# Macaron block kernel: order of layer-norm scaling and normalisation in the VectorE feed-forward steps

A Trainium2 kernel in raw Bass, reviewed for correctness before it was run.

## The reference

~~~python
import numpy as np
import jax
import jax.numpy as jnp
def _softmax(x, axis=-1):
    return jax.nn.softmax(x, axis=axis)
def _gelu(x):
    return jax.nn.gelu(x, approximate=True)
def _silu(x):
    return jax.nn.silu(x)
def _sigmoid(x):
    return jax.nn.sigmoid(x)
def _layernorm(x, axis=-1, eps=1e-05):
    m = jnp.mean(x, axis=axis, keepdims=True)
    v = jnp.var(x, axis=axis, keepdims=True)
    return (x - m) / jnp.sqrt(v + eps)
def _scatter_add(tgt, idx, src, axis=0):
    return tgt.at[idx].add(src)
def _segment_sum(src, seg, n):
    return jax.ops.segment_sum(src, seg, n)
kernel_name = 'mk_macaron_d1_jaxref_r8_198225'
def setup_inputs(seed: int=0):
    np.random.seed(seed)
    _w = jnp.asarray
    def _L0_attn_setup():
        import jax, jax.numpy as jnp
        import numpy as np
        EMBED = 128
        HEADS = 16
        HEAD_DIM = EMBED // HEADS
        key = jax.random.key(seed)
        k1, k2, k3, k4, k5 = jax.random.split(key, 5)
        scale = 1.0 / np.sqrt(EMBED)
        return {'x': jax.random.normal(k1, (4, 256, EMBED), dtype=jnp.float32), 'qkv_w': jax.random.uniform(k2, (3 * EMBED, EMBED), minval=-scale, maxval=scale, dtype=jnp.float32), 'qkv_b': jax.random.uniform(k3, (3 * EMBED,), minval=-scale, maxval=scale, dtype=jnp.float32), 'out_w': jax.random.uniform(k4, (EMBED, EMBED), minval=-scale, maxval=scale, dtype=jnp.float32), 'out_b': jax.random.uniform(k5, (EMBED,), minval=-scale, maxval=scale, dtype=jnp.float32)}
    _L0_attn_in = _L0_attn_setup()
    def _L0_ffn_setup():
        import jax, jax.numpy as jnp
        import numpy as np
        DIM = 128
        HIDDEN = 384
        SCALE = 1.0 / 127.0
        def _dequant(w_int, dtype):
            return w_int.astype(dtype) * jnp.asarray(SCALE, dtype)
        key = jax.random.key(seed)
        k_x, k_g, k_u, k_d = jax.random.split(key, 4)
        x = jax.random.normal(k_x, (4, 256, DIM), dtype=jnp.float32)
        w_gate = jax.random.randint(k_g, (HIDDEN, DIM), -127, 128, dtype=jnp.int32)
        w_up = jax.random.randint(k_u, (HIDDEN, DIM), -127, 128, dtype=jnp.int32)
        w_down = jax.random.randint(k_d, (DIM, HIDDEN), -127, 128, dtype=jnp.int32)
        return {'x': x, 'w_gate': w_gate, 'w_up': w_up, 'w_down': w_down}
    _L0_ffn_in = _L0_ffn_setup()
    _d = {'L0_attn_x': _L0_attn_in['x'], 'L0_attn_qkv_w': _L0_attn_in['qkv_w'], 'L0_attn_qkv_b': _L0_attn_in['qkv_b'], 'L0_attn_out_w': _L0_attn_in['out_w'], 'L0_attn_out_b': _L0_attn_in['out_b'], 'L0_ffn_w_gate': _L0_ffn_in['w_gate'], 'L0_ffn_w_up': _L0_ffn_in['w_up'], 'L0_ffn_w_down': _L0_ffn_in['w_down']}
    _x0 = _d['L0_attn_x']
    _d['L0_attn_x'] = jax.random.normal(jax.random.fold_in(jax.random.key(seed), 1), (4, 1024, 128), dtype=_x0.dtype)
    del _x0
    return _d
def reference(L0_attn_x, L0_attn_qkv_w, L0_attn_qkv_b, L0_attn_out_w, L0_attn_out_b, L0_ffn_w_gate, L0_ffn_w_up, L0_ffn_w_down):
    def _L0_attn_ref(x, qkv_w, qkv_b, out_w, out_b):
        import jax, jax.numpy as jnp
        import numpy as np
        EMBED = 128
        HEADS = 16
        HEAD_DIM = EMBED // HEADS
        b, n, _ = x.shape
        qkv = (jnp.einsum('bne,fe->bnf', x, qkv_w) + qkv_b).reshape(b, n, 3, HEADS, HEAD_DIM)
        q, k, v = (qkv[:, :, 0], qkv[:, :, 1], qkv[:, :, 2])
        scores = jnp.einsum('bnhd,bmhd->bhnm', q, k) / jnp.sqrt(jnp.float32(HEAD_DIM))
        attn = jax.nn.softmax(scores, axis=-1)
        out = jnp.einsum('bhnm,bmhd->bnhd', attn, v).reshape(b, n, EMBED)
        return jnp.einsum('bne,fe->bnf', out, out_w) + out_b
    def _L0_ffn_ref(x, w_gate, w_up, w_down):
        import jax, jax.numpy as jnp
        import numpy as np
        DIM = 128
        HIDDEN = 384
        SCALE = 1.0 / 127.0
        def _dequant(w_int, dtype):
            return w_int.astype(dtype) * jnp.asarray(SCALE, dtype)
        wg = _dequant(w_gate, x.dtype)
        wu = _dequant(w_up, x.dtype)
        wd = _dequant(w_down, x.dtype)
        gate = jnp.einsum('bsd,hd->bsh', x, wg)
        up = jnp.einsum('bsd,hd->bsh', x, wu)
        h = jax.nn.silu(gate) * up
        return jnp.einsum('bsh,dh->bsd', h, wd)
    x = L0_attn_x
    x = x + 0.5 * _L0_ffn_ref(_layernorm(x, axis=-1), L0_ffn_w_gate, L0_ffn_w_up, L0_ffn_w_down)
    x = x + _L0_attn_ref(_layernorm(x, axis=-1), L0_attn_qkv_w, L0_attn_qkv_b, L0_attn_out_w, L0_attn_out_b)
    x = x + 0.5 * _L0_ffn_ref(_layernorm(x, axis=-1), L0_ffn_w_gate, L0_ffn_w_up, L0_ffn_w_down)
    return x
_drawn_inputs = setup_inputs
def setup_inputs(seed=0):
    import zlib
    import numpy as np
    out = dict(_drawn_inputs(seed))
    spreads = {}
    factors = {'L0_attn_qkv_w': 8.0, 'L0_attn_qkv_b': 8.0, 'L0_attn_out_w': 8.0, 'L0_attn_out_b': 64.0}
    for name, (base, spread) in spreads.items():
        noise = np.random.default_rng([zlib.crc32(name.encode()), seed]).standard_normal(out[name].shape)
        drawn = base * np.exp(spread * noise) if base else spread * noise
        out[name] = jnp.asarray(drawn.astype(out[name].dtype))
    for name, factor in factors.items():
        out[name] = (out[name] * factor).astype(out[name].dtype)
    return out
~~~

## The kernel before

This version read memory that it had not written, or went out of bounds:

~~~text
RuntimeError: Attempt to read data for sbuf tensor rstd (id: 9) accessed memory that's uninitialized
~~~

~~~python
from contextlib import ExitStack
import concourse.bass as bass
from concourse import mybir
ALU = mybir.AluOpType
ACT = mybir.ActivationFunctionType
AX = mybir.AxisListType
F32 = mybir.dt.float32
BF16 = mybir.dt.bfloat16
I32 = mybir.dt.int32
P = 128
BATCH, SEQ, DIM = 4, 1024, 128
HEADS = 16
DH = DIM // HEADS
HID = 384
SCALE_INT8 = 1.0 / 127.0
SCALE_QK = float(DH) ** -0.5
EPS = 1e-5
ROWS = BATCH * SEQ
TILES = ROWS // P
BLK = 512
BT = BLK // P
NBLK = ROWS // BLK
CH = HID // P
HP = HEADS // 2
PAIRS = BATCH * HP
UQ = 512
KT = SEQ // P
STEPS = KT // 2
PARTS = 3
QK_ROWS = PARTS * PARTS * DH
ALL_ROWS = QK_ROWS + PARTS
NBUF = 3
VW = 32
LOADS = 1 + PARTS
def past(count):
    return not isinstance(count, int) or count > 0
def run_blocks(eng, step, after_first=None, before_last=None):
    step(0, 0, 0)
    if after_first:
        after_first()
    step(1, 1, 0)
    with eng.Fori(1, NBLK // 2 - 1) as i:
        step(2 * i, 0, i)
        step(2 * i + 1, 1, i)
    if before_last:
        before_last()
    step(NBLK - 2, 0, NBLK // 2 - 1)
    step(NBLK - 1, 1, NBLK // 2 - 1)
def run_pairs(eng, step, head, turns=9):
    for p in range(head):
        step(p, p % NBUF, p // NBUF)
    with eng.Fori(0, turns) as i:
        for k in range(head, head + NBUF):
            step(i * NBUF + k, k % NBUF, i + k // NBUF)
    for p in range(head + turns * NBUF, PAIRS):
        step(p, p % NBUF, p // NBUF)
def macaron(nc, x_in, wqkv_t, qk_b, v_b, wo_t, out_b, wg_t, wu_t, wd_t, out):
    with ExitStack() as ctx:
        def sb(name, shape, dt):
            return ctx.enter_context(nc.sbuf_tensor(name, shape, dt))
        def psum(name, shape):
            return ctx.enter_context(nc.psum_tensor(name, shape, F32))
        def sem(name):
            return ctx.enter_context(nc.semaphore(name))
        q_scr = nc.dram_tensor("q_parts_scratch", [PAIRS, PARTS, DH, 2, SEQ], BF16).ap()
        k_scr = nc.dram_tensor("k_parts_scratch", [PAIRS, PARTS, DH, 2, SEQ], BF16).ap()
        x = sb("x", [P, TILES, DIM], F32)
        stats = sb("stats", [P, TILES, 6], F32)
        mean = sb("mean", [P, TILES], F32)
        rstd = sb("rstd", [P, TILES], F32)
        ln_a = sb("ln_a", [P, TILES], F32)
        ln_b = sb("ln_b", [P, TILES], F32)
        ln_d = sb("ln_d", [P, TILES], F32)
        ln_c = sb("ln_c", [P, TILES], F32)
        eps = sb("eps", [P, 1], F32)
        xn = sb("xn", [P, 2, BT, DIM], F32)
        xT = sb("xT", [P, 2, BLK], F32)
        wi = sb("wi", [P, 3, HID], I32)
        w_gate = sb("w_gate", [P, HID], F32)
        w_up = sb("w_up", [P, HID], F32)
        w_down = sb("w_down", [P, CH, DIM], F32)
        w_qkv = sb("w_qkv", [P, 3 * DIM], F32)
        w_out = sb("w_out", [P, DIM], F32)
        b_qk = sb("b_qk", [P, 2], F32)
        b_v = sb("b_v", [P, 1], F32)
        b_out = sb("b_out", [P, DIM], F32)
        ident = sb("ident", [P, P], F32)
        ident_b = sb("ident_b", [P, P], BF16)
        silu = sb("silu", [P, CH, BLK], F32)
        hid = sb("hid", [P, 2, CH, BLK], F32)
        parts = sb("parts", [P, 2, 2, PARTS, BLK], BF16)
        resid = sb("resid", [P, 2, 2, BLK], F32)
        v_all = sb("v_all", [P, PAIRS, KT, 2 * DH], F32)
        v_stage = sb("v_stage", [P, NBUF, KT, 2, VW], F32)
        q_stack = sb("q_stack", [P, NBUF, 2, SEQ], BF16)
        k_stack = sb("k_stack", [P, NBUF, 2, SEQ], BF16)
        probs = sb("probs", [P, 2, 4, UQ], F32)
        nmax = sb("nmax", [P, 2, 2, BT], F32)
        zero = sb("zero", [P, 1], F32)
        m_res = sb("m_res", [P, 2, BT], F32)
        m_parts = sb("m_parts", [P, 2, 2, PARTS, BT], BF16)
        m_rows = sb("m_rows", [2 * PARTS * BT, 2, P], BF16)
        o_sb = sb("o_sb", [P, 256], F32)
        o_inv = sb("o_inv", [P, 2, 4], F32)
        att = sb("att", [P, PAIRS, KT, 2 * DH], F32)
        att_stage = sb("att_stage", [P, 2, BT, DIM], F32)
        attT = sb("attT", [P, 2, BLK], F32)
        ps_a = [psum(f"ps_a{h}", [P, 2, 512]) for h in range(2)]
        ps_b = [psum(f"ps_b{h}", [P, 512]) for h in range(2)]
        ps_o = psum("ps_o", [P, 512])
        ps_m = psum("ps_m", [P, 512])
        gate_bank = [ps_a[0][:, 0, :], ps_a[1][:, 0, :], ps_b[0][:, :]]
        up_bank = [ps_a[0][:, 1, :], ps_a[1][:, 1, :], ps_b[1][:, :]]
        q_bank = [ps_a[0][:, 0, :], ps_a[0][:, 1, :]]
        k_bank = [ps_a[1][:, 0, :], ps_a[1][:, 1, :]]
        v_bank = [ps_b[0][:, :], ps_b[1][:, :]]
        m_psum = ps_m[:, 256:512].bitcast(BF16)[0:2 * PARTS * BT, 0:P]
        o_psum = ps_m[:, 0:256].rearrange("p (b h q c) -> p b h q c", b=2, h=2, q=2)
        x_loaded = [sem(f"x_loaded{i}") for i in range(2)]
        ffn_w_loaded = sem("ffn_w_loaded")
        attn_w_loaded = sem("attn_w_loaded")
        consts_set = sem("consts_set")
        zeroed = sem("zeroed")
        weights_ready = sem("weights_ready")
        stats_done = sem("stats_done")
        ln_chain = sem("ln_chain")
        var_ready = sem("var_ready")
        std_ready = sem("std_ready")
        xn_ready = sem("xn_ready")
        xT_done = sem("xT_done")
        xT_copied = sem("xT_copied")
        gate_done = sem("gate_done")
        up_done = sem("up_done")
        silu_done = sem("silu_done")
        hid_done = sem("hid_done")
        down_done = sem("down_done")
        res_done = sem("res_done")
        q_done = sem("q_done")
        k_done = sem("k_done")
        v_done = sem("v_done")
        v_copied = sem("v_copied")
        hi_done = sem("hi_done")
        resid_done = sem("resid_done")
        q_mid_done = sem("q_mid_done")
        k_mid_done = sem("k_mid_done")
        q_low_done = sem("q_low_done")
        k_low_done = sem("k_low_done")
        stored = [sem(f"stored{i}") for i in range(2)]
        qk_loaded = [sem(f"qk_loaded{i}") for i in range(NBUF)]
        v_staged = sem("v_staged")
        a_ready = sem("a_ready")
        max_done = sem("max_done")
        split_chain = sem("split_chain")
        m_split = sem("m_split")
        misc_ready = sem("misc_ready")
        misc_read = sem("misc_read")
        m_rows_ready = sem("m_rows_ready")
        m_loaded = [sem(f"m_loaded{i}") for i in range(2)]
        s_ready = sem("s_ready")
        exp_done = sem("exp_done")
        pv_done = sem("pv_done")
        o_copied = sem("o_copied")
        inv_done = sem("inv_done")
        bias_added = sem("bias_added")
        staged = sem("staged")
        attT_done = sem("attT_done")
        attT_copied = sem("attT_copied")
        proj_done = sem("proj_done")
        proj_added = sem("proj_added")
        out_stored = sem("out_stored")
        block = ctx.enter_context(nc.Block())
        @block.sync
        def _(sp):
            x_t = x_in.rearrange("(t p) d -> p t d", p=P)
            for b in range(BATCH):
                sp.dma_start(x[:, KT * b:KT * (b + 1), :],
                             x_t[:, KT * b:KT * (b + 1), :]).then_inc(x_loaded[min(b, 1)], 16)
            def store(n, par, b):
                for t, scr, ready in ((0, q_scr, q_low_done), (1, k_scr, k_low_done)):
                    sp.wait_ge(ready, n + 1)
                    for i in range(PARTS):
                        dst = scr[bass.ds(HP * b, HP), i].rearrange("hp d h t -> hp (d h) t")
                        sp.dma_start(dst[:, :, par * BLK:(par + 1) * BLK],
                                     parts[:, par, t, i, :]).then_inc(stored[par], 16)
            def load_stacks(p, c):
                k_parts = k_scr[bass.ds(p, 1)].rearrange("o i d h t -> o (i d) (h t)")
                sp.dma_start(k_stack[0:QK_ROWS, c, :, :],
                             k_parts.broadcast_to((PARTS, PARTS * DH, 2 * SEQ))).then_inc(qk_loaded[c], 16)
                for i in range(PARTS):
                    lo = i * PARTS * DH
                    q_part = q_scr[bass.ds(p, 1), i].rearrange("o d h t -> o d (h t)")
                    sp.dma_start(q_stack[lo:lo + PARTS * DH, c, :, :],
                                 q_part.broadcast_to((PARTS, DH, 2 * SEQ))).then_inc(qk_loaded[c], 16)
            def wait_stored(blocks):
                for par in range(2):
                    sp.wait_ge(stored[par], 16 * 2 * PARTS * blocks // 2)
            store(0, 0, 0)
            store(1, 1, 0)
            wait_stored(2)
            sp.wait_ge(zeroed, 1)
            load_stacks(0, 0)
            with sp.Fori(1, BATCH) as b:
                store(2 * b, 0, b)
                store(2 * b + 1, 1, b)
            wait_stored(NBLK)
            for p in range(1, NBUF):
                load_stacks(p, p)
            def load_max(v, half, c):
                sp.wait_ge(m_rows_ready, v + 1)
                for h in range(2):
                    dst = q_stack[QK_ROWS:ALL_ROWS, c, h, half * UQ:(half + 1) * UQ]
                    lo = h * PARTS * BT
                    sp.dma_start(dst.rearrange("i (t q) -> i t q", t=BT),
                                 m_rows[lo:lo + PARTS * BT, half, :]).then_inc(m_loaded[half], 16)
            load_max(0, 0, 0)
            def pair(p, c, i):
                load_max(2 * p + 1, 1, c)
                if not (isinstance(p, int) and p == PAIRS - 1):
                    load_max(2 * p + 2, 0, (c + 1) % NBUF)
                if not (isinstance(p, int) and p + NBUF >= PAIRS):
                    sp.wait_ge(s_ready, 4 * STEPS * 2 * (p + 1))
                    load_stacks(p + NBUF, c)
            run_pairs(sp, pair, 1)
            out_t = out.rearrange("(t p) d -> p t d", p=P)
            def write(n, par, b):
                sp.wait_ge(res_done, NBLK + n + 1)
                sp.dma_start(out_t[:, bass.ds(BT * n, BT), :],
                             x[:, bass.ds(BT * n, BT), :]).then_inc(out_stored, 16)
            run_blocks(sp, write)
            sp.wait_ge(out_stored, 16 * NBLK)
        @block.gpsimd
        def _(pool):
            pool.memset(ident[:], 0.0).then_inc(split_chain, 1)
            pool.memset(ident_b[:], 0.0).then_inc(split_chain, 1)
            pool.wait_ge(split_chain, 2)
            pool.affine_select(out=ident[:], in_=ident[:], compare_op=ALU.not_equal, fill=1.0, base=0,
                               pattern=[[-1, P]], channel_multiplier=1)
            pool.affine_select(out=ident_b[:], in_=ident_b[:], compare_op=ALU.not_equal, fill=1.0, base=0,
                               pattern=[[-1, P]], channel_multiplier=1).then_inc(consts_set, 1)
            pool.memset(v_stage[:], 0.0).then_inc(split_chain, 1)
            pool.wait_ge(split_chain, 3)
            pool.memset(v_stage[:, :, :, :, DH:DH + 1], 1.0)
            pool.memset(q_stack[:], 0.0)
            pool.memset(zero[:, :], 0.0)
            pool.memset(k_stack[:], 1.0).then_inc(zeroed, 1)
            def split_block(n, par, b):
                pool.wait_ge(resid_done, 2 * n + 2)
                pool.tensor_tensor(parts[:, par, 1, 1, :], resid[:, par, 1, :],
                                   zero[:, :].broadcast_to((P, BLK)), ALU.add).then_inc(k_mid_done, 1)
                pool.wait_ge(k_mid_done, n + 1)
                pool.tensor_tensor(parts[:, par, 1, 2, :], resid[:, par, 1, :], parts[:, par, 1, 1, :],
                                   ALU.subtract).then_inc(k_low_done, 1)
            pool.wait_ge(zeroed, 1)
            run_blocks(pool, split_block)
            def stage_v(p, c):
                if past(p - NBUF + 1):
                    pool.wait_ge(pv_done, 2 * STEPS * (p - NBUF + 1))
                pool.tensor_tensor(v_stage[:, c, :, :, 0:DH],
                                   v_all[:, bass.ds(p, 1), :, :].rearrange("p o k (h d) -> p (o k) h d", h=2),
                                   zero[:, :].unsqueeze(2).unsqueeze(3).broadcast_to((P, KT, 2, DH)),
                                   ALU.add).then_inc(v_staged, 1)
            def split_max(v, half):
                m, hi, mid, low = (nmax[:, half], m_parts[:, half, :, 0, :], m_parts[:, half, :, 1, :],
                                   m_parts[:, half, :, 2, :])
                pool.wait_ge(max_done, 2 * BT * (v + 1))
                if past(v - 1):
                    pool.wait_ge(misc_ready, v - 1)
                z = zero[:, :].unsqueeze(2).broadcast_to((P, 2, BT))
                pool.tensor_tensor(hi, m, z, ALU.add).then_inc(split_chain, 1)
                pool.wait_ge(split_chain, 3 * v + 4)
                pool.tensor_tensor(m_res[:], m, hi, ALU.subtract).then_inc(split_chain, 1)
                pool.wait_ge(split_chain, 3 * v + 5)
                pool.tensor_tensor(mid, m_res[:], z, ALU.add).then_inc(split_chain, 1)
                pool.wait_ge(split_chain, 3 * v + 6)
                pool.tensor_tensor(low, m_res[:], mid, ALU.subtract).then_inc(m_split, 1)
            pool.wait_ge(v_copied, NBLK)
            stage_v(0, 0)
            split_max(0, 0)
            def pair(p, c, i):
                last = isinstance(p, int) and p == PAIRS - 1
                if not last:
                    stage_v(p + 1, (c + 1) % NBUF)
                split_max(2 * p + 1, 1)
                if not last:
                    split_max(2 * p + 2, 0)
            pool.wait_ge(xn_ready, 2 * NBLK)
            pool.wait_ge(attn_w_loaded, 16 * 5)
            pool.tensor_tensor(x[:], x[:], b_out[:, :].unsqueeze(1).broadcast_to((P, TILES, DIM)),
                               ALU.add).then_inc(bias_added, 1)
            run_pairs(pool, pair, 4)
        @block.scalar
        def _(act):
            act.dma_start(wi[:, 0, :], wg_t).then_inc(ffn_w_loaded, 16)
            act.dma_start(wi[:, 1, :], wu_t).then_inc(ffn_w_loaded, 16)
            act.dma_start(wi[:, 2, :].rearrange("p (c d) -> p c d", c=CH),
                          wd_t.rearrange("(c p) d -> p c d", p=P)).then_inc(ffn_w_loaded, 16)
            def load_attention_weights():
                act.dma_start(w_qkv[:, :], wqkv_t).then_inc(attn_w_loaded, 16)
                act.dma_start(w_out[:, :], wo_t).then_inc(attn_w_loaded, 16)
                act.dma_start(b_qk[:, :], qk_b).then_inc(attn_w_loaded, 16)
                act.dma_start(b_v[:, :], v_b.rearrange("(p o) -> p o", o=1)).then_inc(attn_w_loaded, 16)
                act.dma_start(b_out[:, :], out_b.rearrange("(o d) -> o d", o=1)
                              .broadcast_to((P, DIM))).then_inc(attn_w_loaded, 16)
            def std(k, lo, hi):
                act.wait_ge(var_ready, k + 1)
                act.activation(rstd[:, lo:hi], ln_a[:, lo:hi], ACT.Sqrt, bias=eps[:, 0:1]).then_inc(std_ready, 1)
            def copy_xT(L, par):
                act.wait_ge(xT_done, L + 1)
                act.copy(xT[:, par, :], ps_m[:, :]).then_inc(xT_copied, 1)
            def ffn(f0, l0, after_first=None):
                def step(n, par, b):
                    f = f0 + n
                    for c in range(CH):
                        if c == CH - 1 and not (isinstance(n, int) and n == NBLK - 1):
                            copy_xT(l0 + n + 1, 1 - par)
                        act.wait_ge(gate_done, CH * f + c + 1)
                        if past(CH * f + c + 1 - CH):
                            act.wait_ge(hid_done, CH * f + c + 1 - CH)
                        act.activation(silu[:, c, :], gate_bank[c], ACT.Silu).then_inc(silu_done, 1)
                run_blocks(act, step, after_first)
            std(0, 0, KT)
            copy_xT(0, 0)
            load_attention_weights()
            ffn(0, 0, lambda: std(1, KT, TILES))
            std(2, 0, TILES - BT)
            copy_xT(NBLK, 0)
            std(3, TILES - BT, TILES)
            def qkv_step(n, par, b):
                if past(b):
                    act.wait_ge(stored[par], 16 * 2 * PARTS * b)
                for t, bank, done in ((0, q_bank[par], q_done), (1, k_bank[par], k_done)):
                    act.wait_ge(done, n + 1)
                    act.activation(parts[:, par, t, 0, :], bank, ACT.Identity,
                                   bias=b_qk[:, t:t + 1]).then_inc(hi_done, 1)
                if not (isinstance(n, int) and n == NBLK - 1):
                    copy_xT(NBLK + n + 1, 1 - par)
                v_dst = v_all[:, bass.ds(HP * b, HP), par * BT:(par + 1) * BT, :].rearrange("p hp t e -> p t hp e")
                act.wait_ge(v_done, n + 1)
                act.copy(v_dst, v_bank[par].rearrange("p (t hp e) -> p t hp e", t=BT, hp=HP)).then_inc(v_copied, 1)
            act.wait_ge(attn_w_loaded, 16 * 5)
            run_blocks(act, qkv_step)
            def unit(u, half):
                for s in range(STEPS):
                    g = STEPS * u + s
                    for i in range(4):
                        act.wait_ge(s_ready, 4 * g + i + 1)
                        if i == 0 and past(g - 1):
                            act.wait_ge(pv_done, g - 1)
                        act.activation(probs[:, s % 2, i, :], ps_b[i % 2][:, :], ACT.Exp,
                                       scale=SCALE_QK).then_inc(exp_done, 1)
                        if s == 0 and i == 2 and past(u):
                            copy_o(u - 1)
            def copy_o(u):
                act.wait_ge(pv_done, STEPS * (u + 1))
                act.wait_ge(misc_ready, u + 1)
                act.copy(o_sb[:, :], ps_o[:, 0:256]).then_inc(o_copied, 1)
            for half in range(2):
                unit(half, half)
            with act.Fori(1, PAIRS) as p:
                for half in range(2):
                    unit(2 * p + half, half)
            copy_o(2 * PAIRS - 1)
            def proj_step(n, par, b):
                if past(n - 1):
                    act.wait_ge(attT_done, n - 1)
                act.copy(att_stage[:, par, :, :].rearrange("p t (hp e) -> p t hp e", hp=HP),
                         att[:, bass.ds(HP * b, HP), par * BT:(par + 1) * BT, :]
                         .rearrange("p hp t e -> p t hp e")).then_inc(staged, 1)
                act.wait_ge(attT_done, n + 1)
                if past(n - 1):
                    act.wait_ge(proj_done, n - 1)
                act.activation(attT[:, par, :], ps_b[par][:, :], ACT.Identity,
                               bias=b_v[:, 0:1]).then_inc(attT_copied, 1)
            act.wait_ge(misc_read, 2 * PAIRS + 2)
            run_blocks(act, proj_step, before_last=lambda: std(4, 0, TILES - 2 * BT))
            copy_xT(2 * NBLK, 0)
            std(5, TILES - 2 * BT, TILES)
            ffn(NBLK, 2 * NBLK)
        @block.vector
        def _(dve):
            dve.memset(eps[:, :], EPS).then_inc(consts_set, 1)
            chain = [0]
            def link(ins):
                chain[0] += 1
                ins.then_inc(ln_chain, 1)
                dve.wait_ge(ln_chain, chain[0])
            def variance(lo, hi):
                t = slice(lo, hi)
                mean_e, ss_e, mean_o, ss_o = stats[:, t, 1], stats[:, t, 2], stats[:, t, 4], stats[:, t, 5]
                dve.tensor_tensor(ln_c[:, t], ss_e, ss_o, ALU.add)
                dve.tensor_tensor(ln_d[:, t], mean_e, mean_o, ALU.add)
                link(dve.tensor_tensor(ln_a[:, t], mean_e, mean_o, ALU.subtract))
                dve.tensor_scalar(mean[:, t], ln_d[:, t], 0.5, None, ALU.mult)
                link(dve.scalar_tensor_tensor(ln_b[:, t], ln_a[:, t], 0.25, ln_a[:, t], ALU.mult, ALU.mult))
                dve.scalar_tensor_tensor(ln_a[:, t], ln_c[:, t], 1.0 / DIM, ln_b[:, t], ALU.mult,
                                         ALU.add).then_inc(var_ready, 1)
            def inverse(k, lo, hi):
                dve.wait_ge(std_ready, k + 1)
                link(dve.reciprocal(rstd[:, lo:hi], rstd[:, lo:hi]))
            def norm(n, L, par):
                if past(L - 1):
                    dve.wait_ge(xT_done, L - 1)
                for j in range(BT):
                    t = BT * n + j
                    ins = dve.tensor_scalar(xn[:, par, j, :],
                                            x[:, bass.ds(t, 1), :].rearrange("p o d -> p (o d)"),
                                            mean[:, bass.ds(t, 1)], rstd[:, bass.ds(t, 1)],
                                            ALU.subtract, ALU.mult)
                ins.then_inc(xn_ready, 1)
            def block_stats(n):
                for j in range(BT):
                    t = BT * n + j
                    ins = dve.bn_stats(stats[:, bass.ds(t, 1), :].rearrange("p o s -> p (o s)"),
                                       x[:, bass.ds(t, 1), :].rearrange("p o d -> p (o d)"))
                return ins
            def ffn(f0, l0, with_stats):
                def residual(n):
                    f = f0 + n
                    rows = x[:, bass.ds(BT * n, BT), :].rearrange("p t d -> p (t d)")
                    dve.wait_ge(down_done, f + 1)
                    dve.scalar_tensor_tensor(rows, ps_o[:, :], 0.5, rows, ALU.mult, ALU.add).then_inc(res_done, 1)
                    if with_stats:
                        dve.wait_ge(res_done, f + 1)
                        block_stats(n).then_inc(stats_done, 1)
                def step(n, par, b):
                    f = f0 + n
                    if not (isinstance(n, int) and n >= NBLK - 2):
                        norm(n + 2, l0 + n + 2, par)
                    for c in range(CH):
                        dve.wait_ge(silu_done, CH * f + c + 1)
                        dve.wait_ge(up_done, CH * f + c + 1)
                        dve.tensor_tensor(hid[:, par, c, :], up_bank[c], silu[:, c, :],
                                          ALU.mult).then_inc(hid_done, 1)
                        if c == 0 and past(n):
                            residual(n - 1)
                return step, residual
            def x_stats(first, blocks):
                for n in blocks:
                    ins = block_stats(n)
                link(ins)
            dve.wait_ge(x_loaded[0], 16)
            x_stats(0, range(2))
            variance(0, KT)
            dve.wait_ge(ffn_w_loaded, 16 * 3)
            dve.tensor_scalar(w_gate[:, :], wi[:, 0, :], SCALE_INT8, None, ALU.mult)
            dve.tensor_scalar(w_up[:, :], wi[:, 1, :], SCALE_INT8, None, ALU.mult)
            dve.tensor_scalar(w_down[:, :, :].rearrange("p c d -> p (c d)"), wi[:, 2, :], SCALE_INT8, None,
                              ALU.mult).then_inc(weights_ready, 1)
            inverse(0, 0, KT)
            norm(0, 0, 0)
            norm(1, 1, 1)
            dve.wait_ge(x_loaded[1], 16 * (BATCH - 1))
            x_stats(1, range(2, NBLK))
            variance(KT, TILES)
            step, residual = ffn(0, 0, True)
            run_blocks(dve, step, after_first=lambda: inverse(1, KT, TILES))
            dve.wait_ge(stats_done, NBLK - 1)
            variance(0, TILES - BT)
            inverse(2, 0, TILES - BT)
            norm(0, NBLK, 0)
            residual(NBLK - 1)
            dve.wait_ge(stats_done, NBLK)
            variance(TILES - BT, TILES)
            inverse(3, TILES - BT, TILES)
            norm(1, NBLK + 1, 1)
            def qkv_step(n, par, b):
                for t, bank in ((0, q_bank[par]), (1, k_bank[par])):
                    dve.wait_ge(hi_done, 2 * n + t + 1)
                    if t == 1 and past(n - 1):
                        dve.wait_ge(k_low_done, n - 1)
                    dve.scalar_tensor_tensor(resid[:, par, t, :], bank, b_qk[:, t:t + 1],
                                             parts[:, par, t, 0, :], ALU.add,
                                             ALU.subtract).then_inc(resid_done, 1)
                dve.wait_ge(resid_done, 2 * n + 1)
                dve.tensor_copy(parts[:, par, 0, 1, :], resid[:, par, 0, :]).then_inc(q_mid_done, 1)
                dve.wait_ge(q_mid_done, n + 1)
                dve.tensor_tensor(parts[:, par, 0, 2, :], resid[:, par, 0, :], parts[:, par, 0, 1, :],
                                  ALU.subtract).then_inc(q_low_done, 1)
                if not (isinstance(n, int) and n >= NBLK - 2):
                    norm(n + 2, NBLK + n + 2, par)
            dve.wait_ge(attn_w_loaded, 16 * 5)
            run_blocks(dve, qkv_step)
            def maxima(v, half, s):
                if s == 0 and past(v - 1):
                    dve.wait_ge(m_split, v - 1)
                for h in range(2):
                    dve.wait_ge(a_ready, 2 * BT * v + 2 * s + h + 1)
                    dve.tensor_reduce(nmax[:, half, h, s:s + 1], ps_a[h][:, :, :], AX.XY, ALU.max,
                                      negate=True).then_inc(max_done, 1)
            def read_max(r, v, v_pair, v_half):
                dve.wait_ge(misc_ready, r + 1)
                if past(v_pair):
                    dve.wait_ge(m_loaded[v_half], 16 * 2 * v_pair)
                dve.tensor_copy(m_rows[:, v_half, :], m_psum).then_inc(m_rows_ready, 1)
            def read_sums(r):
                dve.wait_ge(misc_ready, r + 1)
                dve.reciprocal(o_inv[:, :, :].rearrange("p b (h q) -> p b h q", h=2),
                               o_psum[:, :, :, :, DH]).then_inc(inv_done, 1)
            def write_rows(w, w_pair, w_half):
                dve.wait_ge(inv_done, w + 1)
                for h in range(2):
                    dst = att[:, bass.ds(w_pair, 1), w_half * BT:(w_half + 1) * BT, h * DH:(h + 1) * DH]
                    ins = dve.tensor_tensor(
                        dst.rearrange("p o (q b) e -> p b (o q) e", b=2), o_psum[:, :, h, :, 0:DH],
                        o_inv[:, :, 2 * h:2 * h + 2].unsqueeze(3).broadcast_to((P, 2, 2, DH)), ALU.mult)
                ins.then_inc(misc_read, 1)
            for s in range(STEPS):
                maxima(0, 0, s)
            maxima(1, 1, 0)
            maxima(1, 1, 1)
            read_max(0, 0, 0, 0)
            dve.wait_ge(m_rows_ready, 1)
            dve.sem_inc(misc_read, 1)
            maxima(1, 1, 2)
            maxima(1, 1, 3)
            def pair(p):
                last = isinstance(p, int) and p == PAIRS - 1
                first = isinstance(p, int) and p == 0
                for half in range(2):
                    u = 2 * p + half
                    before = not (first and half == 0)
                    for s in range(STEPS):
                        if not last:
                            maxima(u + 2, half, s)
                        if s == 1:
                            if not (last and half == 1):
                                read_max(u + 1, u + 1, p + half, 1 - half)
                            if before:
                                read_sums(u + 1)
                            else:
                                dve.wait_ge(m_rows_ready, u + 2)
                                dve.sem_inc(misc_read, 1)
                        if s == 2 and before:
                            write_rows(u - 1, p + half - 1, 1 - half)
            pair(0)
            with dve.Fori(1, PAIRS - 1) as p:
                pair(p)
            pair(PAIRS - 1)
            read_sums(2 * PAIRS + 1)
            write_rows(2 * PAIRS - 1, PAIRS - 1, 1)
            def proj_step(n, par, b):
                rows = x[:, bass.ds(BT * n, BT), :].rearrange("p t d -> p (t d)")
                dve.wait_ge(proj_done, n + 1)
                dve.tensor_tensor(rows, ps_a[par][:, 0, :], rows, ALU.add).then_inc(proj_added, 1)
                dve.wait_ge(proj_added, n + 1)
                block_stats(n).then_inc(stats_done, 1)
            def first_variance():
                dve.wait_ge(stats_done, 2 * NBLK - 2)
                variance(0, TILES - 2 * BT)
            dve.wait_ge(bias_added, 1)
            run_blocks(dve, proj_step, before_last=first_variance)
            inverse(4, 0, TILES - 2 * BT)
            norm(0, 2 * NBLK, 0)
            norm(1, 2 * NBLK + 1, 1)
            dve.wait_ge(stats_done, 2 * NBLK)
            variance(TILES - 2 * BT, TILES)
            inverse(5, TILES - 2 * BT, TILES)
            step, residual = ffn(NBLK, 2 * NBLK, False)
            run_blocks(dve, step)
            residual(NBLK - 1)
        @block.tensor
        def _(pe):
            def transpose_xn(L, par):
                pe.wait_ge(xn_ready, L + 1)
                if past(L):
                    pe.wait_ge(xT_copied, L)
                for j in range(BT):
                    mm = pe.transpose(ps_m[:, j * P:(j + 1) * P], xn[:, par, j, :], ident[:, :])
                mm.then_inc(xT_done, 1)
            def ffn(f0, l0):
                def hidden(n, par, c):
                    f = f0 + n
                    free = CH * f + c + 1 - CH
                    if c == 0:
                        pe.wait_ge(xT_copied, l0 + n + 1)
                    if past(free):
                        pe.wait_ge(silu_done, free)
                    pe.matmul(gate_bank[c], w_gate[:, c * P:(c + 1) * P], xT[:, par, :],
                              start=True, stop=True).then_inc(gate_done, 1)
                    if past(free):
                        pe.wait_ge(hid_done, free)
                    pe.matmul(up_bank[c], w_up[:, c * P:(c + 1) * P], xT[:, par, :],
                              start=True, stop=True).then_inc(up_done, 1)
                def down(n, par):
                    f = f0 + n
                    pe.wait_ge(hid_done, CH * (f + 1))
                    if past(f):
                        pe.wait_ge(res_done, f)
                    for j in range(BT):
                        for c in range(CH):
                            mm = pe.matmul(ps_o[:, j * P:(j + 1) * P], hid[:, par, c, j * P:(j + 1) * P],
                                           w_down[:, c, :], start=(c == 0), stop=(c == CH - 1))
                    mm.then_inc(down_done, 1)
                def step(n, par, b):
                    hidden(n, par, 0)
                    if past(n):
                        down(n - 1, 1 - par)
                    hidden(n, par, 1)
                    if not (isinstance(n, int) and n == NBLK - 1):
                        transpose_xn(l0 + n + 1, 1 - par)
                    hidden(n, par, 2)
                run_blocks(pe, step)
                down(NBLK - 1, 1)
            pe.wait_ge(consts_set, 2)
            transpose_xn(0, 0)
            pe.wait_ge(weights_ready, 1)
            ffn(0, 0)
            transpose_xn(NBLK, 0)
            def qkv_step(n, par, b):
                pe.wait_ge(xT_copied, NBLK + n + 1)
                if past(n - 1):
                    pe.wait_ge(resid_done, 2 * (n - 1))
                pe.matmul(q_bank[par], w_qkv[:, 0:DIM], xT[:, par, :], start=True, stop=True).then_inc(q_done, 1)
                pe.matmul(k_bank[par], w_qkv[:, DIM:2 * DIM], xT[:, par, :],
                          start=True, stop=True).then_inc(k_done, 1)
                if not (isinstance(n, int) and n == NBLK - 1):
                    transpose_xn(NBLK + n + 1, 1 - par)
                if past(n - 1):
                    pe.wait_ge(v_copied, n - 1)
                for j in range(BT):
                    mm = pe.matmul(v_bank[par][:, j * P:(j + 1) * P], xT[:, par, j * P:(j + 1) * P],
                                   w_qkv[:, 2 * DIM:3 * DIM], start=True, stop=True)
                mm.then_inc(v_done, 1)
            pe.wait_ge(attn_w_loaded, 16 * 5)
            run_blocks(pe, qkv_step)
            def scores_a(v, c, half, s, h, kh):
                q0 = half * UQ + s * P
                index = 2 * BT * v + 2 * s + h
                if kh == 0 and past(index - 1):
                    pe.wait_ge(max_done, index - 1)
                mm = pe.matmul(ps_a[h][:, kh, :], q_stack[0:QK_ROWS, c, h, q0:q0 + P],
                               k_stack[0:QK_ROWS, c, h, kh * 512:(kh + 1) * 512], start=True, stop=True)
                if kh == 1:
                    mm.then_inc(a_ready, 1)
            def scores_b(u, c, half, s, i):
                kt, h = 2 * s + i // 2, i % 2
                index = 4 * (STEPS * u + s) + i
                if past(index - 1):
                    pe.wait_ge(exp_done, index - 1)
                pe.matmul(ps_b[h][:, :], k_stack[0:ALL_ROWS, c, h, kt * P:(kt + 1) * P],
                          q_stack[0:ALL_ROWS, c, h, half * UQ:(half + 1) * UQ],
                          start=True, stop=True).then_inc(s_ready, 1)
            def pv(u, p, c, s, k):
                pe.wait_ge(exp_done, 4 * (STEPS * u + s) + 2 * k + 2)
                if s == 0 and k == 0:
                    pe.wait_ge(v_staged, p + 1)
                    if past(u):
                        pe.wait_ge(o_copied, u)
                kt = 2 * s + k
                for h in range(2):
                    for q in range(2):
                        j = 2 * h + q
                        mm = pe.matmul(ps_o[VW * j:VW * (j + 1), 0:256], v_stage[:, c, kt, h, :],
                                       probs[:, s % 2, 2 * k + h, q * 256:(q + 1) * 256],
                                       start=(kt == 0), stop=(kt == KT - 1))
                if k == 1:
                    mm.then_inc(pv_done, 1)
            def shared_round(r, v, v_half, w):
                if past(r):
                    pe.wait_ge(misc_read, r)
                if w is not None:
                    pe.wait_ge(o_copied, w + 1)
                    for b in range(2):
                        mm = pe.transpose(ps_m[:, b * P:(b + 1) * P], o_sb[:, b * P:(b + 1) * P], ident[:, :])
                if v is not None:
                    pe.wait_ge(m_split, v + 1)
                    mm = pe.transpose(m_psum, m_parts[:, v_half].rearrange("p h i t -> p (h i t)"), ident_b[:, :])
                mm.then_inc(misc_ready, 1)
            pe.wait_ge(v_copied, NBLK)
            pe.wait_ge(resid_done, 2 * NBLK)
            for v in range(2):
                if v == 0:
                    pe.wait_ge(qk_loaded[0], 16 * LOADS)
                for s in range(STEPS):
                    if v == 1 and s == 2:
                        shared_round(0, 0, 0, None)
                    for h in range(2):
                        for kh in range(2):
                            scores_a(v, 0, v, s, h, kh)
            def pair(p, c, turn):
                last = isinstance(p, int) and p == PAIRS - 1
                first = isinstance(p, int) and p == 0
                nxt = (c + 1) % NBUF
                for half in range(2):
                    u = 2 * p + half
                    pe.wait_ge(m_loaded[half], 16 * 2 * (p + 1))
                    if half == 0 and not last:
                        pe.wait_ge(qk_loaded[nxt], 16 * LOADS * (turn + (1 if c < NBUF - 1 else 2)))
                    for s in range(STEPS):
                        for i in range(4):
                            if not last:
                                scores_a(u + 2, nxt, half, s, i // 2, i % 2)
                            scores_b(u, c, half, s, i)
                            if i % 2 == 0:
                                if s > 0:
                                    pv(u, p, c, s - 1, i // 2)
                                elif half == 1:
                                    pv(u - 1, p, c, STEPS - 1, i // 2)
                                elif not first:
                                    pv(u - 1, p - 1, (c - 1) % NBUF, STEPS - 1, i // 2)
                        if s == 1:
                            shared_round(u + 1, None if last and half == 1 else u + 1, 1 - half,
                                         None if first and half == 0 else u - 1)
            run_pairs(pe, pair, 4)
            for k in range(2):
                pv(2 * PAIRS - 1, PAIRS - 1, (PAIRS - 1) % NBUF, STEPS - 1, k)
            shared_round(2 * PAIRS + 1, None, None, 2 * PAIRS - 1)
            def transpose_att(n, par):
                pe.wait_ge(staged, n + 1)
                if past(n - 1):
                    pe.wait_ge(attT_copied, n - 1)
                for j in range(BT):
                    mm = pe.transpose(ps_b[par][:, j * P:(j + 1) * P], att_stage[:, par, j, :], ident[:, :])
                mm.then_inc(attT_done, 1)
            def proj_step(n, par, b):
                if not (isinstance(n, int) and n == NBLK - 1):
                    transpose_att(n + 1, 1 - par)
                pe.wait_ge(attT_copied, n + 1)
                if past(n - 1):
                    pe.wait_ge(proj_added, n - 1)
                for j in range(BT):
                    mm = pe.matmul(ps_a[par][:, 0, j * P:(j + 1) * P], attT[:, par, j * P:(j + 1) * P], w_out[:, :],
                                   start=True, stop=True)
                mm.then_inc(proj_done, 1)
            pe.wait_ge(misc_read, 2 * PAIRS + 2)
            transpose_att(0, 0)
            run_blocks(pe, proj_step)
            transpose_xn(2 * NBLK, 0)
            pe.wait_ge(proj_added, NBLK)
            ffn(NBLK, 2 * NBLK)
def kernel(L0_attn_x, L0_attn_qkv_w, L0_attn_qkv_b, L0_attn_out_w, L0_attn_out_b, L0_ffn_w_gate, L0_ffn_w_up,
           L0_ffn_w_down):
    import numpy as np
    import concourse.bacc as bacc
    from concourse.bass_utils import run_bass_kernel_spmd as run
    w_qk = np.asarray(L0_attn_qkv_w)[:2 * DIM].reshape(2, HP, 2, DH, DIM).transpose(0, 1, 3, 2, 4)
    w_all = np.concatenate([w_qk.reshape(2 * DIM, DIM), np.asarray(L0_attn_qkv_w)[2 * DIM:]])
    b_qk = np.asarray(L0_attn_qkv_b)[:2 * DIM].reshape(2, HP, 2, DH).transpose(0, 1, 3, 2)
    arrays = {
        "x_in": np.ascontiguousarray(L0_attn_x).reshape(ROWS, DIM),
        "wqkv_t": np.ascontiguousarray(w_all.T),
        "qk_b": np.ascontiguousarray(b_qk.reshape(2, DIM).T),
        "v_b": np.ascontiguousarray(np.asarray(L0_attn_qkv_b)[2 * DIM:]),
        "wo_t": np.ascontiguousarray(np.asarray(L0_attn_out_w).T),
        "out_b": np.ascontiguousarray(L0_attn_out_b),
        "wg_t": np.ascontiguousarray(np.asarray(L0_ffn_w_gate).T),
        "wu_t": np.ascontiguousarray(np.asarray(L0_ffn_w_up).T),
        "wd_t": np.ascontiguousarray(np.asarray(L0_ffn_w_down).T),
    }
    nc = bacc.Bacc("TRN2", target_bir_lowering=False, num_devices=1)
    args = [nc.dram_tensor(name, a.shape, mybir.dt.from_np(a.dtype), kind="ExternalInput").ap()
            for name, a in arrays.items()]
    out = nc.dram_tensor("out", (ROWS, DIM), F32, kind="ExternalOutput").ap()
    macaron(nc, *args, out)
    r = run(nc, [arrays], core_ids=[0])
    return r.results[0]["out"].reshape(BATCH, SEQ, DIM)
~~~

## The change

The kernel computes FFN, 16-head attention and FFN over 4×1024 tokens in raw Bass, with layer-norm statistics on VectorE and the square root on ScalarE. The first feed-forward pass normalises two blocks ahead, and blocks 2 to 7 need the reciprocal that `inverse(1, KT, TILES)` produces. The change moves `norm(n + 2, ...)` to the end of each feed-forward step. It also calls `inverse(1, KT, TILES)` inside step 0, just before the first normalisation that needs it, so `rstd` is complete when `norm` reads it.

~~~diff
--- before.py
+++ after.py
@@ -423,17 +423,19 @@
                         dve.wait_ge(res_done, f + 1)
                         block_stats(n).then_inc(stats_done, 1)
                 def step(n, par, b):
                     f = f0 + n
-                    if not (isinstance(n, int) and n >= NBLK - 2):
-                        norm(n + 2, l0 + n + 2, par)
                     for c in range(CH):
                         dve.wait_ge(silu_done, CH * f + c + 1)
                         dve.wait_ge(up_done, CH * f + c + 1)
                         dve.tensor_tensor(hid[:, par, c, :], up_bank[c], silu[:, c, :],
                                           ALU.mult).then_inc(hid_done, 1)
                         if c == 0 and past(n):
                             residual(n - 1)
+                    if f0 == 0 and isinstance(n, int) and n == 0:
+                        inverse(1, KT, TILES)
+                    if not (isinstance(n, int) and n >= NBLK - 2):
+                        norm(n + 2, l0 + n + 2, par)
                 return step, residual
             def x_stats(first, blocks):
                 for n in blocks:
                     ins = block_stats(n)
@@ -452,9 +454,9 @@
             dve.wait_ge(x_loaded[1], 16 * (BATCH - 1))
             x_stats(1, range(2, NBLK))
             variance(KT, TILES)
             step, residual = ffn(0, 0, True)
-            run_blocks(dve, step, after_first=lambda: inverse(1, KT, TILES))
+            run_blocks(dve, step)
             dve.wait_ge(stats_done, NBLK - 1)
             variance(0, TILES - BT)
             inverse(2, 0, TILES - BT)
             norm(0, NBLK, 0)
~~~

## The check

The check is the build for the chip, then a run in the instruction-level simulator with its race detector on. The run must end, and the outputs must be finite and agree with the reference within bounds. The ways it can end:

A. it passes
B. a data race: two accesses to the same memory (SBUF, PSUM or DRAM) that nothing orders, a PSUM bank conflict among them
C. a semaphore race: a wait that different increments can meet, or an increment or clear that is not ordered with a wait and can change what the wait sees
D. deadlock or hang: instructions wait on each other for ever, whether the build finds the cycle, the simulator stops, or the run times out
E. NaN or inf turns up in an output or on the way
F. wrong values: finite, but they differ from the reference by more than the check allows
G. a read of memory that was never written or still holds another tile's data, or an access out of bounds
H. the build refuses the kernel: no space, an operand or instruction that the hardware rules do not allow, or a check of the builder such as low-precision accumulation
I. the chip stops the program with an error

## The review, before the run

**The changed area.** `inverse(0, 0, KT)` fills `rstd` for tiles 0–7, and `norm(2)` reads tiles 8–11. In step 0 `inverse(1, KT, TILES)` now precedes `norm(2)`. It waits for `std_ready` 2, which ScalarE gives after its own step 0. That step needs `xT_done` 2, and so only `norm(1)`, which is already issued. VectorE issues `var_ready` 2 before the feed-forward starts. There is no cycle here.

In step n, ScalarE's third chunk needs the transpose of block n+1. `norm(n+1)` now sits at the end of step n-1, which is early enough. The `xn[par]` reuse is held by `dve.wait_ge(xT_done, L - 1)`. `link` keeps its program order: the new call is the eighth link, and it is made once because `f0 == 0` and n is the integer 0.

The earlier run stopped at this point, so everything later needs the same scrutiny.

**Checked and found safe**
- FFN banks: gate waits for `silu_done`, up for `hid_done`, and `ps_o` for `res_done`, each with the right offset.
- QKV: `parts[par]` is held by `stored[par]` at 96·b, six DMAs of 16 per block. VectorE and Pool inherit that through `hi_done` and `resid_done`.
- Stacks: `load_stacks(p + NBUF, c)` waits for `s_ready` 32(p+1), and the PE waits for `qk_loaded` at 64 per load. Rows 72–74 are separate partitions.
- `o_sb`: the `misc_ready` wait in `copy_o` is one round short. However, `pv_done` 4(u+1) comes after that round's transposes in PE order, so the reuse is ordered.
- Shared rounds: there are 66 `misc_ready` and 66 `misc_read` increments (1 + 1 + 63 + 1), matching `2 * PAIRS + 2`.
- `m_rows`, `nmax`, `m_parts`, `probs` and `v_stage` each wait for the use two or three generations back.
- Numerics: three bf16 parts give nine products, the row maximum is subtracted before `Exp`, and the value bias is added after normalisation.
- Space: about 167 KB per partition and eight PSUM banks.

**Least trusted place: the projection phase.** `run_blocks` with `NBLK = 8` runs steps 0, 1, then 2–5 in the loop, then `before_last()`, then 6 and 7.

- ScalarE: `before_last=lambda: std(4, 0, TILES - 2 * BT)` waits for `var_ready` 5. Steps 0–5 have brought `staged` to 6. The seventh increment is in ScalarE's step 6, behind this wait.
- VectorE: the fifth `var_ready` comes from `first_variance`, which waits for `stats_done` at `2 * NBLK - 2` = 14. The first FFN gives 8, so all six projection steps 0–5 are needed. Step 5 waits for `proj_done` 6.
- PE: `proj_step(5)` starts with `transpose_att(n + 1, 1 - par)`, that is block 6. Its first line is `pe.wait_ge(staged, n + 1)`, here 7. The matmuls that raise `proj_done` to 6 come after it.

The cycle is closed. ScalarE's `std(4)` waits for VectorE's variance, which waits for PE's projection of block 5. That sits behind PE's transpose of block 6, which waits for ScalarE's staging of block 6, and that sits behind `std(4)`. Each engine runs its stream in order and nothing else increments `staged`, `proj_done` or `var_ready`. The PE's one-block lookahead needs ScalarE one step further than its `before_last` position allows.

The other `std` calls have no such cycle. `std(2)` and `std(3)` follow a finished feed-forward loop, and `std(1)` depends on statistics made before the loop.

All earlier phases appear ordered and initialised, so the run should reach this point and stop there.

Chances: A 4%, B 3%, C 1%, D 86%, E 1%, F 2%, G 1%, H 1%, I 1%.

Forecast: D

## The result

The version deadlocked.

~~~text
DeadlockException: Deadlock detected!
simulate(): machine quiescent with 7 timeline(s) still parked — deadlock:
  core 0 I-1217: parked on SemWait { wait: SyncWait { sync_type: semaphore, id: 109, ant_name: Some("var_ready"), wait_mode: sem_ge_imm, wait_value: Some(5), wait_reg: None }, receive_overhead_ns: 8 }
  core 0 I-1219: parked on DeviceAcquire { device: Engine { engine: Activation, component: WAIT_STAGE }, role: OTHER, parts: DeviceParts { mask: 65535, mode: 0 } }
  core 0 I-1221: parked on DeviceAcquire { device: Engine { engine: Activation, component: WAIT_STAGE }, role: OTHER, parts: DeviceParts { mask: 65535, mode: 0 } }
  core 0 I-299: parked on SemWait { wait: SyncWait { sync_type: semaphore, id: 119, ant_name: Some("res_done"), wait_mode: sem_ge_imm, wait_value: Some(9), wait_reg: None }, receive_overhead_ns: 0 }
  core 0 I-5266: parked on SemWait { wait: SyncWait { sync_type: semaphore, id: 151, ant_name: Some("staged"), wait_mode: sem_ge_reg, wait_value: None, wait_reg: Some("PE_tmp_5263") }, receive_overhead_ns: 12 }
  core 0 I-5543: parked on SemWait { wait: SyncWait { sync_type: semaphore, id: 96, ant_name: Some("barrier_Pool_Activation_PE_DVE_SP_gather"), wait_mode: sem_ge_imm, wait_value: Some(4), wait_reg: None }, receive_overhead_ns: 8 }
  core 0 I-5654: parked on SemWait { wait: SyncWait { sync_type: semaphore, id: 154, ant_name: Some("proj_done"), wait_mode: sem_ge_reg, wait_value: None, wait_reg: Some("DVE_tmp_2357") }, receive_overhead_ns: 11 }
  Core 0: DVE waits for PE, PE waits for ACT, ACT waits for DVE.
  The program has branches, so an instruction said to be still to come may never run.
  Core 0: DVE is stuck at I-5654 (FusedRegOps, just before kernel.py:546): proj_done (Sem154) is 5 and must be >= 6. PE I-5262 (Matmult, kernel.py:724) adds 1 on each pass of its loop, and PE is stuck in that loop at I-5266; 3 more instructions would add to it.
  Core 0: PE is stuck at I-5266 (EventSemaphore, just before kernel.py:715): staged (Sem151) is 6 and must be >= 7. ACT I-1219 (TensorCopy, kernel.py:366) would add 1, but comes 1 instruction after I-1217, where ACT is stuck; 1 more instruction would add to it.
  Core 0: ACT is stuck at I-1217 (Activation, kernel.py:306): var_ready (Sem109) is 4 and must be >= 5. DVE I-2432 (TensorScalarPtr, kernel.py:395) would add 1, but comes 20 instructions after I-5654, where DVE is stuck; 1 more instruction would add to it.
[cut]
~~~

## The repair

A later version passed the same check. Against the failing version:

~~~diff
--- before.py
+++ after.py
@@ -360,18 +360,22 @@
                 for half in range(2):
                     unit(2 * p + half, half)
             copy_o(2 * PAIRS - 1)
-            def proj_step(n, par, b):
+            def stage(n, par, b):
                 if past(n - 1):
                     act.wait_ge(attT_done, n - 1)
                 act.copy(att_stage[:, par, :, :].rearrange("p t (hp e) -> p t hp e", hp=HP),
                          att[:, bass.ds(HP * b, HP), par * BT:(par + 1) * BT, :]
                          .rearrange("p hp t e -> p t hp e")).then_inc(staged, 1)
+            def proj_step(n, par, b):
+                if not (isinstance(n, int) and n == NBLK - 1):
+                    stage(n + 1, 1 - par, b + par)
                 act.wait_ge(attT_done, n + 1)
                 if past(n - 1):
                     act.wait_ge(proj_done, n - 1)
                 act.activation(attT[:, par, :], ps_b[par][:, :], ACT.Identity,
                                bias=b_v[:, 0:1]).then_inc(attT_copied, 1)
             act.wait_ge(misc_read, 2 * PAIRS + 2)
+            stage(0, 0, 0)
             run_blocks(act, proj_step, before_last=lambda: std(4, 0, TILES - 2 * BT))
             copy_xT(2 * NBLK, 0)
             std(5, TILES - 2 * BT, TILES)
~~~

## Which parts matter

Each of these was run through the same check:

- the repair without its part at lines 375 to 375 (from `run_blocks(act, proj_step, before_last=lambda: std(4, 0, TILES - 2 * B`) of the failing version: produced NaN or inf ("NonfiniteError: ps_b0 has 65536 nan elements, 100%")

## Why

**Where the fault sits.** It is in the projection phase, in code that this change does not touch. All three engines call `run_blocks` there. With `NBLK = 8` it runs steps 0 and 1, then the loop `eng.Fori(1, NBLK // 2 - 1)` with steps 2 and 3 (i = 1) and steps 4 and 5 (i = 2), then `before_last()`, then steps 6 and 7.

**The three streams in code order.**

- ScalarE: each `proj_step(n)` raises `staged` once. Steps 0 to 5 make it 6. Next comes `before_last=lambda: std(4, 0, TILES - 2 * BT)`, whose first line waits for `var_ready` 5. The copy that raises `staged` to 7 is in step 6, after that wait.
- VectorE: step 5 begins with `dve.wait_ge(proj_done, n + 1)`, which is 6. Only after it comes `first_variance`, which waits for `stats_done` at `2 * NBLK - 2` = 14 (8 from the first FFN plus projection steps 0 to 5) and then gives the fifth `var_ready`.
- PE: `proj_step(5)` begins with `transpose_att(n + 1, 1 - par)`, for block 6. Its first line, `pe.wait_ge(staged, n + 1)`, waits for 7. The matmuls that raise `proj_done` to 6 come after it.

So ScalarE at `std(4)` waits for a variance that VectorE has behind its wait for `proj_done` 6. VectorE waits for matmuls that PE has behind its wait for `staged` 7. PE waits for a copy that ScalarE has behind `std(4)`. No other line raises any of the three semaphores.

The tool reports these values: `var_ready` is 4 and needs 5, `proj_done` is 5 and needs 6, `staged` is 6 and needs 7. The parked wait for `res_done` 9 is the store of output block 0 in SP's `write` (`NBLK + n + 1` with n = 0), a consequence. So is the parked block-end barrier.

**The cause in one sentence.** PE looks one block ahead, while ScalarE staged a block only in that block's own step, so the hook before step 6 cut the lookahead off from its producer.

**What the change did.** Moving `norm` and adding `inverse(1, KT, TILES)` to step 0 has nothing to do with the deadlock. It removed the earlier read of unwritten `rstd`, and the run now gets past it. The projection code is the same in the version before, so by the code the cycle was already there, out of sight because that run stopped earlier.

**The repair.** It splits `stage` out of ScalarE's step and calls `stage(n + 1, 1 - par, b + par)` at the head of step n. After steps 0 to 5, blocks 0 to 6 are staged and `staged` is 7 before `std(4)`. PE can then transpose block 6 and finish block 5, VectorE reaches 14, and `var_ready` 5 arrives. This cures the order and does not hide it.

The index `b + par` is right: n = 2i gives block 2i+1 of batch i, and n = 2i+1 gives block 2i+2 of batch i+1. Slot reuse stays guarded, because staging n+1 waits for `attT_done` n, which covers block n-1 in the same slot.

The line `stage(0, 0, 0)` is a necessary part. It is the insertion at line 375, and the run without it ended with NaN in all 65536 elements of `ps_b0`. By the code, step 0 then stages block 1 into slot 1 and makes `staged` 1. PE takes that for block 0 and transposes slot 0, which was never written.

**Not settled.** No run left out the earlier staging alone; that it is what breaks the cycle rests on the counts and on the whole repair passing. Removing the ScalarE hook and putting `std(4, ...)` directly after `run_blocks`, before `copy_xT(2 * NBLK, 0)`, would also break the cycle by the counts (not run).

## On a chip

On a chip the three engines should hang in the same way, and the run would end in an execution timeout. This rests on the code and on the Trainium skill's "Debugging Trainium Hangs", which lists an unsatisfiable set of semaphore waits as a cause of kernel hangs; no chip run is shown.

## The review in hindsight

The review named the right letter and the exact cycle. The deciding step was to write out `run_blocks` with `NBLK = 8` and place `before_last()` between steps 5 and 6, then count: `staged` at 6 against the 7 that `transpose_att` of block 6 asks for, `proj_done` 6 behind it, and `stats_done` 14 behind that. The tool's message has the same numbers for `staged` and `proj_done`; it does not mention `stats_done`.

A second step made that possible. The review noted that the earlier run had stopped at the changed place, so "everything later needs the same scrutiny". The fault lay in lines that the diff does not show.

One small gap: in "The other `std` calls have no such cycle" it justified `std(1)`, `std(2)` and `std(3)` but said nothing of `std(5, TILES - 2 * BT, TILES)`. That call follows the whole projection loop and `copy_xT(2 * NBLK, 0)`. The passing version keeps it in place, so the omission did no harm.

## What to carry to other kernels

When a fix lets a run get past its first error, check the code after that point as if it were new: here the next fault was in lines that the change did not touch. Where one engine works a block ahead, count how far its producer has got at every hook placed between loop steps, with real semaphore values for the last trip before the hook. When the producer is moved a step earlier, add the prologue for block 0 with it, since a count alone does not say which block was produced: without it here, the consumer read an unwritten slot and gave NaN.
